# A change to a kernel

A Trainium2 kernel in raw Bass. Each change is traced through the code before it is run; then its result is given, and at the end why.

## The inputs

The reference program's inputs, by name, type and shape:

~~~text
L0_attn_x: float32 [2, 4096, 512]
L0_attn_time_maa_x: float32 [512]
L0_attn_time_maa: float32 [4, 1, 1, 512]
L0_attn_maa_w1: float32 [128, 512]
L0_attn_maa_w2: float32 [4, 32, 512]
L0_attn_decay_w1: float32 [64, 512]
L0_attn_decay_w2: float32 [64, 512]
L0_attn_aaa_w1: float32 [16, 512]
L0_attn_aaa_w2: float32 [16, 512]
L0_attn_kkk_w1: float32 [16, 512]
L0_attn_kkk_w2: float32 [16, 512]
L0_attn_gate_w1: float32 [128, 512]
L0_attn_gate_w2: float32 [128, 512]
L0_attn_ma_w1: float32 [16, 512]
L0_attn_ma_w2: float32 [16, 512]
L0_attn_mk_w1: float32 [16, 512]
L0_attn_mk_w2: float32 [16, 512]
L0_attn_time_decay: float32 [512]
L0_attn_time_faaaa: float32 [512]
L0_attn_time_aaaaa: float32 [512]
L0_attn_time_misc_a: float32 [512]
L0_attn_time_misc_k: float32 [512]
L0_attn_Wr: float32 [512, 512]
L0_attn_Wk: float32 [512, 512]
L0_attn_Wv: float32 [512, 512]
L0_attn_Wo: float32 [512, 512]
L0_attn_ln_w: float32 [512]
L0_attn_ln_b: float32 [512]
L0_ffn_weight_q: int8 [512, 512]
L0_ffn_weight_scale: float32 [512]
L0_ffn_bias: float32 [512]
~~~

## The kernel

This version passes the check below. Parts that the changes do not touch are left out, as marked.

~~~python
from contextlib import ExitStack
import concourse.bass as bass
from concourse import mybir
F32 = mybir.dt.float32
BF16 = mybir.dt.bfloat16
I32 = mybir.dt.int32
ALU = mybir.AluOpType
ACT = mybir.ActivationFunctionType
AX = mybir.AxisListType
P = 128
HS = 32
CHUNK = 32
HALF = CHUNK // 2
TB = 64
# ... lines 15 to 24 left out
def count(i, per_tile, k):
    return i * per_tile + k
def rwkv_ffn_kernel(nc, a, out):
# ... lines 28 to 30 left out
    NC = TB // CHUNK
    G = KB * B * NC
    GS = KB * B
    TOK = B * TB
    W = KB * TOK
    NT = T // TB
    assert TOK == P and W == 512 and C % P == 0
    with ExitStack() as ctx:
        def sb(name, shape, dt=F32):
            return ctx.enter_context(nc.sbuf_tensor(name, shape, dt))
        def sem(name):
            return ctx.enter_context(nc.semaphore(name))
# ... lines 43 to 62 left out
        mask_b = sb("mask_b", [P, 2, CHUNK])
        mask_k = sb("mask_k", [P, 2, CHUNK])
        mask_half = sb("mask_half", [P, CHUNK])
        ident_half = sb("ident_half", [P, HALF])
# ... lines 67 to 81 left out
        XWA, XK, XV, XRG = range(4)
# ... lines 83 to 86 left out
        lnsig = sb("lnsig", [P, W])
        cum = sb("cum", [P, W])
        ga, gma, gmk = sb("ga", [P, W]), sb("gma", [P, W]), sb("gmk", [P, W])
        kraw, kk, sq, rn = (sb(n, [P, W]) for n in ("kraw", "kk", "sq", "rn"))
        kmod = sb("kmod", [P, G, CHUNK])
        kept = sb("kept", [P, W])
        pdec = sb("pdec", [P, G, CHUNK + 1])
        pinv = sb("pinv", [P, G, CHUNK + 1])
        kkp = sb("kkp", [P, G, CHUNK])
        kss = sb("kss", [P, G])
        val = sb("val", [P, W])
        aq = sb("aq", [P, 2, G, CHUNK])
        aq_state = sb("aq_state", [P, 3, G, CHUNK])
        bt, kt = sb("bt", [P, G, CHUNK]), sb("kt", [P, G, CHUNK])
# ... lines 101 to 107 left out
        vT = sb("vT", [P, G, HS])
# ... lines 109 to 111 left out
        qkT = sb("qkT", [P, G, HS])
        rk = sb("rk", [P, G])
        stacked = sb("stacked", [P, 2, G, 2, HS])
        streamed = sb("streamed", [P, 3, 2, G, CHUNK])
        first = sb("first", [P, 6, G, CHUNK])
        pw = sb("pw", [P, G, 2, CHUNK])
        pt = in_spare(G)
        te = in_spare(G)
        km = spare[:, spare_used[0]:spare_used[0] + 3 * G * CHUNK].rearrange("p (j g t) -> p j g t", j=3, t=CHUNK)
        bt2, kt2 = (in_spare(2 * G).rearrange("p (g h) t -> p g h t", h=2) for _ in range(2))
        tx = sb("tx", [P, G, CHUNK])
# ... lines 123 to 125 left out
        rkv = sb("rkv", [P, W])
# ... lines 127 to 138 left out
        fb = [ctx.enter_context(nc.psum_tensor(f"bank{n}", [P, 512], F32)) for n in range(4)]
        bank_a, bank_b = (ctx.enter_context(nc.psum_tensor(f"bank_{n}", [P, 1024], F32)) for n in "ab")
        MIX_BANK = (1, 3, 2, 0)
        (x_loaded, res_loaded, stored, mix_loaded, project_loaded, loaded, zeroed, pool_const, const_done, masks_done,
         ffn_done) = (
            sem(n) for n in ("x_loaded", "res_loaded", "stored", "mix_loaded", "project_loaded", "loaded", "zeroed",
                             "pool_const", "const_done", "masks_done", "ffn_done"))
        (p_xT, p_lo, p_xm, p_hid, p_hg, p_z, p_gates, p_k, p_v, p_r) = (
            sem(f"p_{n}") for n in "xT lo xm hid hg z gates k v r".split())
        (v_st1, v_shift1, v_xx, v_mix, v_xm, v_w, v_cum, v_kk, v_sqT, v_kss, v_ss, v_rn, v_kkn, v_a, v_b,
         v_wm, v_k, v_q) = (
            sem(f"v_{n}") for n in
            "st1 shift1 xx mix xm w cum kk sqT kss ss rn kkn a b wm k q".split())
        (a_xn, a_carry, a_xT, a_lo, a_hid, a_hg, a_z, a_sig, a_a, a_ma, a_mk, a_k, a_sq, a_lnsig, a_p, a_pinv,
         a_lnss, a_rn, a_ew, a_v) = (
            sem(f"a_{n}") for n in
            "xn carry xT lo hid hg z sig a ma mk k sq lnsig p pinv lnss rn ew v".split())
# ... lines 156 to 167 stand in the diff
            sem(f"v_{n}") for n in "ysqT yvar yrs z1 yg x2 st2 x2n qs q1 q2 ffn".split())
        a_ysq, a_lnv, a_rstd, a_affine, a_qT = (sem(f"a_{n}") for n in "ysq lnv rstd affine qT".split())
        g_z3, g_rs2, g_x2b, g_out = (sem(f"g_{n}") for n in "z3 rs2 x2b out".split())
        x_tiles = a["x"].rearrange("b (n t) c -> n b t c", t=TB)
        out_tiles = out.rearrange("b (n t) c -> n b t c", t=TB)
        def rows(name):
            return a[name].rearrange("(k p) n -> p k n", p=P)
# ... lines 175 to 214 left out
        def quad(h):
            return slice(HS * h, HS * h + HS)
        def two_heads(h):
            return slice(2 * HS * h, 2 * HS * h + 2 * HS)
        def pairs(bank):
            return bank[:].rearrange("p (g j t) -> p g j t", j=2, t=CHUNK)
        RHS, OUT, NEW, SOL = range(4)
        def step_part(part):
            return bank_b[:].rearrange("p (g j t) -> p g j t", j=4, t=CHUNK)[:, :, part, :]
        POWERS = 3
        @block.sync
        def _(sp):
# ... lines 227 to 254 left out
            def move_queries(m):
                sp.wait_ge(g_aqs, count(m, 1, 1))
                sp.wait_ge(p_rhs, count(m, NC, 0))
                for pair in range(2):
                    sp.dma_start(streamed[P // 2:, :, pair], aq_state[two_heads(pair)]).then_inc(queries_moved, 16)
            def move_keys(m):
                sp.wait_ge(v_km, count(m, 1, 1))
                sp.wait_ge(v_klT, count(m, 1, 1))
                sp.wait_ge(p_rhs, count(m, NC, 0))
                for pair in range(2):
                    sp.dma_start(streamed[:P // 2, :, pair], km[two_heads(pair)]).then_inc(keys_moved, 16)
# ... lines 266 to 286 left out
        def _(pool):
# ... lines 288 to 295 left out
            def constants():
# ... lines 297 to 313 left out
                for t in (chunk_reset, pdec, pinv):
# ... lines 315 to 318 left out
                then(pool.memset(chunk_reset[:].rearrange("p (g t) -> p g t", t=CHUNK)[:, :, 0:1], 0.0))
                pool.memset(stacked[:], 0.0).then_inc(v_state, 1)
                pool.memset(xT[:, :, :, 0:1], 0.0).then_inc(const_done, 1)
            def masks():
                then(pool.memset(ident32[:], 0.0))
                for t in (mask_b, mask_k, mask_half):
                    then(pool.memset(t[:], 1.0))
                for h in range(QH):
# ... lines 327 to 331 left out
                    keep(mask_b[q, 0, HALF:], -HALF, 1, 0)
                    keep(mask_b[q, 1, :], 0, -1, 1)
                    keep(mask_half[q, 0:HALF], HALF - 1, -1, 0)
                    keep(mask_half[q, HALF:], -HALF, 1, 0)
                nc.gpsimd.tensor_tensor(ident_half[:], ident32[:, 0:HALF], ident32[:, HALF:],
# ... lines 337 to 339 left out
                nc.gpsimd.tensor_tensor(first[:, 1, :, HALF:], ident_half[:].unsqueeze(1).to_broadcast([P, G, HALF]),
                                        ident_half[:].unsqueeze(1).to_broadcast([P, G, HALF]),
                                        ALU.mult).then_inc(masks_done, 1)
            def by_chunk(t):
                return t[:].rearrange("p (g t) -> p g t", t=CHUNK)
            def mul(out_, in0, in1):
                return nc.gpsimd.tensor_tensor(out_, in0, in1, ALU.mult)
# ... lines 347 to 351 left out
            def mixed_inputs(i, first, last):
                for n in range(first, last + 1):
                    pool.wait_ge(v_xm, count(i, 4, n + 1))
                    add(xm[n][:], xm[n][:], xT[:, :, :, 1:]).then_inc(g_xm, 1)
            def kept_keys(i):
                pool.wait_ge(v_k, count(i, 1, 0))
# ... lines 358 to 368 stand in the diff
            def bonus(m):
                pool.wait_ge(v_q, count(m, 1, 1))
                pool.wait_ge(v_k, count(m, 1, 1))
                mul(qk, aq[:, 1], kt[:]).then_inc(g_qk, 1)
            def weighted_bonus(m):
                pool.wait_ge(v_qkT, count(m, 1, 1))
                by_block = qkT[:].rearrange("p (k n) t -> p k n t", k=KB)
                mul(by_block, by_block, faaaa_T[:].unsqueeze(2).to_broadcast([P, KB, B * NC, HS])).then_inc(g_qkf, 1)
            def bonus_values(m):
                pool.wait_ge(v_rk, count(m, 1, 1))
                mul(qkT[:], vT_raw, rk[:].unsqueeze(2).to_broadcast([P, G, HS])).then_inc(g_rkv, 1)
            def state_queries(m):
# ... lines 381 to 383 left out
                mul(aq_state[:, 0:2], aq[:], whole.unsqueeze(1).to_broadcast([P, 2, G, CHUNK]))
                mul(aq_state[:, 2], ident32[:].unsqueeze(1).to_broadcast([P, G, HS]),
                    whole.to_broadcast([P, G, HS])).then_inc(g_aqs, 1)
            def add_bonus(n):
                pool.wait_ge(a_affine, count(n, 1, 1))
                add(yc[:], yc[:], rkv[:]).then_inc(g_z3, 1)
# ... lines 390 to 399 left out
            def tile_step(i, mix=True, project=True, solve=True, finish=True):
# ... lines 401 to 405 left out
                if project:
                    kept_keys(i)
                if solve:
                    bonus(m)
                if finish:
                    add_bonus(n)
# ... lines 412 to 425 stand in the diff
            tile_step(-1, project=False, solve=False, finish=False)
            masks()
            tile_step(0, solve=False, finish=False)
            pool.wait_ge(masks_done, 1)
            pool.wait_ge(loaded, LOADED)
            pool.wait_ge(ffn_done, 2)
# ... lines 432 to 438 left out
        def _(act):
            def run(out_, in_, func, **kw):
                return nc.scalar.activation(out_, in_, func, **kw)
            def normalised(i):
                act.wait_ge(v_shift1, count(i, 1, 1))
                act.wait_ge(p_lo, count(i, 1, 0))
                run(xn[:], xin[:], ACT.Identity, scale=rs1[:, 1:2], bias=shift1[:]).then_inc(a_xn, 1)
            def front_transposed(i):
                act.wait_ge(g_xm, count(i, 4, 0))
                act.wait_ge(v_mix, count(i, 1, 0))
                run(xT[:, :, :, 0:1], xT[:, :, :, TB:TB + 1], ACT.Copy).then_inc(a_carry, 1)
                act.wait_ge(a_carry, count(i, 1, 1))
                act.wait_ge(p_xT, count(i, 1, 1))
                run(xT[:, :, :, 1:], fb[3][:].rearrange("p (k b t) -> p k b t", k=KB, b=B),
                    ACT.Copy).then_inc(a_xT, 1)
            def low_rank(i):
                act.wait_ge(p_lo, count(i, 1, 1))
                run(lo[:], fb[3][:, 0:TOK], ACT.Tanh).then_inc(a_lo, 1)
            def hidden(i, n):
                act.wait_ge(p_hid, count(i, 2, n + 1))
                if n == 0:
                    run(hid[0][0:LIN, :], fb[3][0:LIN, 0:TOK], ACT.Tanh)
                    run(hid[0][LIN:, :], fb[3][LIN:, 0:TOK], ACT.Identity, bias=one_wa[LIN:, :]).then_inc(a_hid, 1)
                else:
                    run(hid[1][0:HS, :], fb[2][0:HS, 0:TOK], ACT.Tanh)
                    run(hid[1][HS:, :], fb[2][HS:LIN, 0:TOK], ACT.Identity, bias=one_k[HS:LIN, :]).then_inc(a_hid, 1)
            def gate_hidden(i):
                act.wait_ge(p_hg, count(i, 1, 1))
                act.wait_ge(p_g, count(i, 1, 0))
                run(hid[2][:], fb[1][:, 0:TOK], ACT.Tanh).then_inc(a_hg, 1)
            def keys(i):
# ... lines 470 to 478 stand in the diff
                act.wait_ge(v_sqT, count(i, 1, 0))
                if i >= 2:
                    act.wait_ge(v_ysqT, count(i - 2, 1, 1))
                run(sq[:], kk[:], ACT.Square).then_inc(a_sq, 1)
            def a_gate(i):
                act.wait_ge(p_gates, count(i, 1, 1))
                act.wait_ge(v_b, count(i, 1, 0))
                run(ga[:], fb[0][:], ACT.Sigmoid, scale=-1.0).then_inc(a_a, 1)
            def ma_gate(i):
                act.wait_ge(p_gates, count(i, 1, 1))
                run(gma[:], fb[2][:], ACT.Sigmoid, scale=-1.0).then_inc(a_ma, 1)
            def mk_gate(i):
                act.wait_ge(p_gates, count(i, 1, 1))
                run(gmk[:], fb[3][:], ACT.Sigmoid).then_inc(a_mk, 1)
            def log_sigmoid(i):
                act.wait_ge(a_sig, count(i, 1, 1))
                act.wait_ge(v_w, count(i, 1, 0))
                run(lnsig[:], sig[:], ACT.Ln, bias=sig_floor[:]).then_inc(a_lnsig, 1)
# ... lines 497 to 505 stand in the diff
                run(pinv[:, :, 0:CHUNK], cum_c, ACT.Exp, scale=DECAY_SCALE).then_inc(a_pinv, 1)
                run(pdec[:, :, 0:CHUNK], cum_c, ACT.Exp, scale=-DECAY_SCALE).then_inc(a_p, 1)
            def key_decay(i):
                act.wait_ge(v_wm, count(i, 1, 1))
                run(z[:], z[:], ACT.Exp).then_inc(a_ew, 1)
            def values(i):
                act.wait_ge(p_v, count(i, 1, 1))
                act.wait_ge(v_vraw, count(i, 1, 0))
                run(val[:], fb[1][:], ACT.Copy).then_inc(a_v, 1)
# ... lines 515 to 520 stand in the diff
            def solution(m, c):
                act.wait_ge(p_u, count(m, NC, c + 1))
                by_parity(u2, step_part(SOL)).then_inc(a_u, 1)
            def removal_pairs(m):
                act.wait_ge(v_b, count(m, 1, 1))
                act.wait_ge(p_sb, count(m, 1, 0))
                act.wait_ge(keys_moved, count(m, 32, 0))
                by_parity(bt2, bt[:]).then_inc(a_b2, 1)
            def key_pairs(m):
                act.wait_ge(v_k, count(m, 1, 1))
                act.wait_ge(p_sk, count(m, 1, 0))
                by_parity(kt2, kt[:]).then_inc(a_k2, 1)
            def value_pairs(m):
                act.wait_ge(v_vT, count(m, 1, 1))
                act.wait_ge(p_rhs, count(m, NC, 0))
                for pair in range(2):
                    for h in range(2):
                        ins = run(stacked[:P // 2, pair, :, h, :], vT[two_heads(pair)], ACT.Identity,
                                  scale=parity[two_heads(pair), h:h + 1])
                ins.then_inc(a_vT2, 1)
            def outputs(m, c):
                act.wait_ge(v_state, count(m, NC, c + 2))
                act.wait_ge(v_z1, count(m, 1, 0))
                run(y_sb[:].rearrange("p (g c t) -> p g c t", c=NC, t=CHUNK)[:, :, c, :],
                    step_part(OUT), ACT.Copy).then_inc(a_y, 1)
            def output_gate(m):
                act.wait_ge(p_g, count(m, 1, 1))
                act.wait_ge(v_yg, count(m, 1, 0))
                run(gate[:], fb[2][:], ACT.Copy).then_inc(a_g, 1)
            def squared_heads(n):
                act.wait_ge(a_y, count(n, NC, NC))
                act.wait_ge(v_ysqT, count(n, 1, 0))
                act.wait_ge(v_sqT, min(count(n + 1, 1, 1), NT))
                run(ysq[:], y_sb[:], ACT.Square).then_inc(a_ysq, 1)
            def exp_tables():
                nc.scalar.preload_act_table_set("natural_log_exp_and_others")
            def log_variance(n):
                act.wait_ge(v_yvar, count(n, 1, 1))
                run(gn_var[:], gn_var[:], ACT.Ln, scale=1.0 / HS, bias=gn_eps[:]).then_inc(a_lnv, 1)
            def inverse_deviation(n):
                act.wait_ge(a_lnv, count(n, 1, 1))
                run(gn_var[:], gn_var[:], ACT.Exp, scale=-0.5).then_inc(a_rstd, 1)
            def head_affine(n):
                act.wait_ge(v_z1, count(n, 1, 1))
                for k in range(KB):
                    c = slice(k * TOK, (k + 1) * TOK)
                    ins = run(yc[:, c], yc[:, c], ACT.Identity, scale=ln_w[:, k:k + 1], bias=ln_b[:, k:k + 1])
                ins.then_inc(a_affine, 1)
            def quantised(n):
                act.wait_ge(p_qT, count(n, 1, 1))
                run(qT[:], fb[1][:].bitcast(BF16)[:, 0:W].rearrange("p (k t) -> p k t", k=KB),
                    ACT.Copy).then_inc(a_qT, 1)
            def tile_step(i, mix=True, project=True, solve=True, finish=True):
# ... lines 574 to 581 left out
                    keys(i)
                if finish:
                    squared_heads(n)
                if project:
                    ma_gate(i)
                    a_gate(i)
# ... lines 588 to 598 stand in the diff
                if finish:
                    head_affine(n)
                if solve:
                    value_pairs(m)
                if project:
                    log_sigmoid(i)
# ... lines 605 to 607 left out
                    power(m, 2)
                if project:
                    values(i)
                if mix:
                    front_transposed(j)
                if project:
# ... lines 614 to 623 stand in the diff
                    gate_hidden(i)
                if finish:
                    quantised(n)
                if mix:
                    hidden(j, 0)
                    hidden(j, 1)
# ... lines 630 to 642 left out
        def _(dve):
            V = nc.vector
            def tt(out_, in0, in1, op):
                return V.tensor_tensor(out_, in0, in1, op)
            def by_chunk(t):
                return t[:].rearrange("p (g t) -> p g t", t=CHUNK)
# ... lines 649 to 657 stand in the diff
                dve.wait_ge(g_rs1, count(i, 1, 1))
# ... lines 659 to 667 stand in the diff
                                                 ALU.mult, ALU.add)
                ins.then_inc(v_mix, 1)
            def mixed_inputs(i, first, last):
                for n in range(first, last + 1):
                    dve.wait_ge(p_xm, count(i, 1, 1))
                    g = (1, 2, 3, 0)[n]
                    bank = fb[MIX_BANK[n]]
                    for k in range(KB):
                        ins = V.scalar_tensor_tensor(
                            xm[n][:, k], bank[:, k * TOK:(k + 1) * TOK].rearrange("p (b t) -> p b t", b=B),
                            maa[:, g, k:k + 1], xx[:, k], ALU.add, ALU.mult)
                    ins.then_inc(v_xm, 1)
            def removal_keys(i):
                dve.wait_ge(p_gates, count(i, 1, 1))
                dve.wait_ge(a_k, count(i, 1, 1))
                tt(kk[:], fb[1][:], kraw[:], ALU.subtract).then_inc(v_kk, 1)
            def decay_sums(i):
# ... lines 685 to 747 stand in the diff
                dve.wait_ge(p_sk, count(m, 1, 1))
                dve.wait_ge(keys_moved, count(m, 32, 0))
                tt(km[:, 0:2].rearrange("p j g t -> p g j t"), pairs(bank_b), mask_k[:].unsqueeze(1).to_broadcast([P, G, 2, CHUNK]),
                   ALU.mult).then_inc(v_km, 1)
            def power(m, k):
                dve.wait_ge(p_pw, count(m, POWERS, k + 1))
                dve.wait_ge(a_pw, count(m, POWERS, k + 1))
                V.transpose(pt, pairs(bank_a)[:, :, 0, :]).then_inc(v_ptT, 1)
                before = first[:, 1] if k == 0 else pw[:, :, 1, :]
                tt(pw[:, :, 1, :], pairs(bank_a)[:, :, 1, :], before, ALU.add).then_inc(v_sums, 1)
            def half_inverse(m):
                dve.wait_ge(p_t4, count(m, 1, 1))
                tt(te[:, :, HALF:], bank_a[:, 0:G * CHUNK].rearrange("p (g t) -> p g t", t=CHUNK)[:, :, 0:HALF],
# ... lines 761 to 777 stand in the diff
                dve.wait_ge(p_rhs, count(m, NC, c + 1))
                V.transpose(rhs_sb[:], step_part(RHS)).then_inc(v_rhs, 1)
            def update_state(m, c):
                dve.wait_ge(p_s, count(m, NC, c + 1))
                for h in range(QH):
                    to = stacked[quad(2 + h % 2), h // 2, :, h % 2, :].rearrange("p (g c) t -> p g c t", c=NC)
                    ins = V.transpose(to[:, :, 1 - c, :], step_part(NEW)[quad(h)])
                ins.then_inc(v_state, 1)
            def bonus_sums(m):
                dve.wait_ge(g_qkf, count(m, 1, 1))
                V.tensor_reduce(rk[:], qkT[:], AX.X, ALU.add).then_inc(v_rk, 1)
            def bonus_rows(m):
                dve.wait_ge(g_qk, count(m, 1, 1))
                V.transpose(qkT[:], qk).then_inc(v_qkT, 1)
            def bonus(m):
# ... lines 793 to 806 stand in the diff
                dve.wait_ge(g_z3, count(n, 1, 1))
                dve.wait_ge(a_g, count(n, 1, 1))
                tt(yc[:], yc[:], gate[:], ALU.mult).then_inc(v_yg, 1)
            def residual(n):
# ... lines 811 to 835 stand in the diff
                dve.wait_ge(p_ffn, count(n, 1, 1))
                V.scalar_tensor_tensor(o_sb[:], fb[1][:], qs[:, 1:2], ffn_scale[:], ALU.mult,
                                       ALU.mult).then_inc(v_ffn, 1)
            def tile_step(i, mix=True, project=True, solve=True, finish=True):
# ... lines 840 to 864 stand in the diff
                    scores_k(m)
                if finish:
                    gate_heads(n)
                if project:
                    decay_sums(i)
                if solve:
# ... lines 871 to 905 stand in the diff
            dve.wait_ge(mix_loaded, MIX_LOADED)
            tile_step(-1, project=False, solve=False, finish=False)
            tile_step(0, solve=False, finish=False)
            dve.wait_ge(loaded, LOADED)
            V.tensor_copy(w_ffn[:], w_ffn_int[:, :, :, 0]).then_inc(ffn_done, 1)
            dve.wait_ge(ffn_done, 1)
            V.memset(te, 0.0)
            V.transpose(faaaa_T[:], faaaa[:].unsqueeze(2).to_broadcast([P, KB, HS])).then_inc(ffn_done, 1)
# ... lines 914 to 921 left out
        def _(pe):
# ... lines 923 to 939 left out
            def step_systems(c):
                return systems([(j, j * NC + c) for j in range(GS)])
            def step_pairs(c):
                return head_pairs([(j, j * NC + c) for j in range(GS)])
            def both(t):
                return t.rearrange("p h t -> p (h t)")
            def transposed_input(i):
                pe.wait_ge(a_xn, count(i, 1, 1))
                pe.wait_ge(a_mk, count(i, 1, 0))
                for k in range(KB):
                    ins = nc.tensor.transpose(fb[3][:, k * TOK:(k + 1) * TOK], xn[:, k * P:(k + 1) * P], ident[:])
                ins.then_inc(p_xT, 1)
            def low_rank(i):
                pe.wait_ge(v_mix, count(i, 1, 1))
                full(fb[3], w_maa1, mix, [0]).then_inc(p_lo, 1)
            def mixed_inputs(i):
                pe.wait_ge(a_lo, count(i, 1, 1))
                pe.wait_ge(a_hg, count(i, 1, 0))
                pe.wait_ge(v_q, count(i, 1, 0))
                pe.wait_ge(a_sig, count(i, 1, 0))
                if i >= 2:
                    pe.wait_ge(a_g, count(i - 2, 1, 1))
                if i >= 3:
                    pe.wait_ge(v_x2, count(i - 3, 1, 1))
                for o in range(KB):
                    for n in (XWA, XK, XV, XRG):
                        g = quad((1, 2, 3, 0)[n])
                        ins = mm(fb[MIX_BANK[n]][:, o * TOK:(o + 1) * TOK], w_maa2[g, o * P:(o + 1) * P], lo[g, :],
                                 start=True, stop=True)
                ins.then_inc(p_xm, 1)
            def hidden(i, n):
                x, w = ((xm[XWA], w_hwa), (xm[XK], w_hk))[n]
                pe.wait_ge(g_xm, count(i, 4, n + 1))
                pe.wait_ge(v_xm, count(i, 4, n + 2))
                full(fb[(3, 2)[n]], w, x, [0]).then_inc(p_hid, 1)
            def keys(i, blocks):
                if blocks[0] == 0:
                    pe.wait_ge(g_xm, count(i, 4, XK + 1))
                    pe.wait_ge(v_xm, count(i, 4, XRG + 1))
                ins = full(fb[0], w_k, xm[XK], blocks)
                if blocks[-1] == KB - 1:
                    ins.then_inc(p_k, 1)
            def gates(i):
                pe.wait_ge(a_hid, count(i, 2, 2))
                pe.wait_ge(a_k, count(i, 1, 1))
# ... lines 985 to 987 left out
                for o in range(KB):
                    for n in (AAA, MA, KKK, MK):
                        bank = fb[(0, 2, 1, 3)[n]]
# ... lines 991 to 995 left out
            def decay_gate(i):
                pe.wait_ge(a_a, count(i, 1, 1))
                second(fb[0], w_dec2, hid[0], range(KB)).then_inc(p_z, 1)
            def queries(i, blocks):
                if blocks[0] == 0:
                    pe.wait_ge(g_xm, count(i, 4, XRG + 1))
                    pe.wait_ge(a_ma, count(i, 1, 1))
                ins = full(fb[2], w_r, xm[XRG], blocks)
                if blocks[-1] == KB - 1:
                    ins.then_inc(p_r, 1)
            def gate_hidden(i):
                pe.wait_ge(a_v, count(i, 1, 1))
                full(fb[1], w_gate1, xm[XRG], [0]).then_inc(p_hg, 1)
            def values(i, blocks):
                if blocks[0] == 0:
                    pe.wait_ge(g_xm, count(i, 4, XV + 1))
                    pe.wait_ge(v_kk, count(i, 1, 1))
                ins = full(fb[1], w_v, xm[XV], blocks)
                if blocks[-1] == KB - 1:
                    ins.then_inc(p_v, 1)
            def output_gate(m):
                pe.wait_ge(a_hg, count(m, 1, 1))
                pe.wait_ge(v_q, min(count(m + 1, 1, 1), NT))
                second(fb[2], w_gate2, hid[2], range(KB)).then_inc(p_g, 1)
            def scores(bank, keys_):
                for n, g, q in head_pairs([(g, g) for g in range(G)]):
                    ins = mm(bank[q, 64 * n:64 * n + 64], both(keys_[q, g]),
                             aq[q, :, g], start=True, stop=True)
                return ins
            def scores_b(m):
                pe.wait_ge(v_q, count(m, 1, 1))
                pe.wait_ge(a_b2, count(m, 1, 1))
                pe.wait_ge(v_t, count(m, 1, 0))
                scores(bank_a, bt2).then_inc(p_sb, 1)
            def scores_k(m):
                pe.wait_ge(a_k2, count(m, 1, 1))
                pe.wait_ge(a_y, count(m, NC, 0))
# ... lines 1033 to 1039 stand in the diff
                for n, g, q in ALL:
                    ins = mm(bank_a[q, 64 * n:64 * n + 64], pt[q, g, :],
                             first[q, 0:2, g] if k == 0 else both(pw[q, g]), start=True, stop=True)
                ins.then_inc(p_pw, 1)
            def half_inverse(m):
                pe.wait_ge(v_sums, count(m, POWERS, POWERS))
                pe.wait_ge(v_ptT, count(m, POWERS + 1, POWERS + 1))
                for n, g, q in ALL:
                    ins = mm(bank_a[q, CHUNK * n:CHUNK * (n + 1)], pt[q, g, :], pw[q, g, 1, :], start=True, stop=True)
                ins.then_inc(p_t4, 1)
            def inverse(m):
                pe.wait_ge(v_teT, count(m, 1, 1))
                pe.wait_ge(v_t4, count(m, 1, 1))
                for n, g, q in ALL:
                    ins = mm(bank_a[q, HALF * n:HALF * (n + 1)], pt[q, g, :], pw[q, g, 1, HALF:], start=True, stop=True)
                ins.then_inc(p_t, 1)
            def from_values_and_state(m, c):
# ... lines 1057 to 1061 left out
                if c == 1:
                    pe.wait_ge(a_y, count(m, NC, 1))
                pe.wait_ge(v_state, count(m, NC, c + 1))
                for j in range(GS):
                    g = j * NC + c
                    for pair in range(2):
                        ins = mm(bank[two_heads(pair), 4 * CHUNK * j:4 * CHUNK * j + 3 * CHUNK],
# ... lines 1069 to 1071 left out
            def solve_step(m, c):
                bank = bank_b
                pe.wait_ge(v_t, count(m, 1, 1))
                pe.wait_ge(v_rhs, count(m, NC, c + 1))
                for j, g, q in step_systems(c):
                    ins = mm(bank[q, 4 * CHUNK * j + 3 * CHUNK:4 * CHUNK * (j + 1)], tx[q, g, :], rhs_sb[q, j, :],
                             start=False, stop=True, skip_group_check=True)
                ins.then_inc(p_u, 1)
            def from_solutions(m, c):
                bank = bank_b
                own = 2 + 2 * (m % 2)
                if c == 0:
                    pe.wait_ge(v_blT, count(m, 1, 1))
                pe.wait_ge(a_u, count(m, NC, c + 1))
                for j, g, q in step_pairs(c):
                    ins = mm(bank[q, 4 * CHUNK * j + CHUNK:4 * CHUNK * j + 3 * CHUNK], both(u2[q, j]),
                             first[q, own:own + 2, g], start=False, stop=True,
                             skip_group_check=True)
                ins.then_inc(p_s, 1)
            def project_out(n, blocks):
# ... lines 1092 to 1094 left out
                for k in blocks:
                    ins = mm(fb[0][:], yc[:, k * TOK:(k + 1) * TOK], w_o[:, k, :], start=(k == 0), stop=(k == KB - 1))
                if blocks[-1] == KB - 1:
                    ins.then_inc(p_o, 1)
            def quantised(n):
                pe.wait_ge(v_q2, count(n, 1, 1))
                pe.wait_ge(v_xm, min(count(n + 3, 4, XWA + 1), 4 * NT))
                pe.wait_ge(a_hg, min(count(n + 2, 1, 1), NT))
                for k in range(KB):
                    ins = nc.tensor.transpose(fb[1][:].bitcast(BF16)[:, k * TOK:(k + 1) * TOK],
                                              q_bf[:, k * P:(k + 1) * P], ident_bf[:])
                ins.then_inc(p_qT, 1)
            def feed_forward(n):
                pe.wait_ge(a_qT, count(n, 1, 1))
                for k in range(KB):
                    ins = mm(fb[1][:], qT[:, k, :], w_ffn[:, k, :], start=(k == 0), stop=(k == KB - 1))
                ins.then_inc(p_ffn, 1)
            def tile_step(i, mix=True, project=True, solve=True, finish=True):
# ... lines 1113 to 1169 left out
                if mix:
                    mixed_inputs(j)
# ... lines 1172 to 1223 left out
~~~

## The check

Each version is built for the chip and then run in the instruction-level simulator with its race detector on. The run must end, and the outputs must be finite and agree with the reference within bounds. A version can fail by a data race, a semaphore race, a deadlock, NaN or inf, wrong values, a read of memory that it has not written, or a refusal by the build. The simulator fills memory that was never written with NaN and refuses most reads of bytes that still belong to an earlier tile.

## Change 1, to the kernel above

~~~diff
--- before.py
+++ after.py
@@ -156,12 +156,13 @@
         g_rs1, g_xm, g_keep, g_kp, g_kz, g_kkp = (sem(f"g_{n}") for n in "rs1 xm keep kp kz kkp".split())
         (p_sb, p_sk, p_pw, p_t4, p_t, p_rhs, p_u, p_s, p_g) = (
             sem(f"p_{n}") for n in "sb sk pw t4 t rhs u s g".split())
-        (v_vraw, v_vsum, v_vT, v_qkT, v_rk, v_blT, v_klT, v_pm, v_km, v_e, v_ptT, v_sums, v_te, v_t4, v_tx,
+        (v_vraw, v_vsum, v_vT, v_qkT, v_rk, v_blT, v_klT, v_pm, v_km, v_ptT, v_sums, v_te, v_t4,
          v_teT, v_t, v_rhs, v_state, v_rkv) = (
             sem(f"v_{n}") for n in
-            "vraw vsum vT qkT rk blT klT pm km e ptT sums te t4 tx teT t rhs state rkv".split())
+            "vraw vsum vT qkT rk blT klT pm km ptT sums te t4 teT t rhs state rkv".split())
         a_pw, a_u, a_y, a_g, a_b2, a_k2, a_vT2 = (sem(f"a_{n}") for n in "pw u y g b2 k2 vT2".split())
         g_qk, g_qkf, g_rkv, g_aqs = (sem(f"g_{n}") for n in "qk qkf rkv aqs".split())
+        a_e, a_tx = sem("a_e"), sem("a_tx")
         keys_moved, queries_moved = (sem(f"{n}_moved") for n in ("keys", "queries"))
         p_o, p_qT, p_ffn = (sem(f"p_{n}") for n in "o qT ffn".split())
         (v_ysqT, v_yvar, v_yrs, v_z1, v_yg, v_x2, v_st2, v_x2n, v_qs, v_q1, v_q2, v_ffn) = (
@@ -358,11 +359,15 @@
                 pool.wait_ge(a_a, count(i, 1, 1))
                 pool.wait_ge(a_ma, count(i, 1, 1))
                 mul(kept[:], ga[:], gma[:]).then_inc(g_keep, 1)
-            def undecayed(i):
+            def keys_undecayed(i):
                 pool.wait_ge(a_pinv, count(i, 1, 1))
+                pool.wait_ge(a_k, count(i, 1, 1))
                 mul(kmod[:], by_chunk(kraw), pinv[:, :, 1:]).then_inc(g_kp, 1)
+            def removals_undecayed(i):
+                pool.wait_ge(a_pinv, count(i, 1, 1))
                 pool.wait_ge(v_kkn, count(i, 1, 1))
                 mul(kkp[:], by_chunk(kk), pinv[:, :, 1:]).then_inc(g_kkp, 1)
+            def keys_weighted(i):
                 pool.wait_ge(g_kp, count(i, 1, 1))
                 pool.wait_ge(a_ew, count(i, 1, 1))
                 mul(kmod[:], kmod[:], by_chunk(z)).then_inc(g_kz, 1)
@@ -412,14 +417,19 @@
                 if solve:
                     weighted_bonus(m)
                 if project:
-                    undecayed(i)
+                    keys_undecayed(i)
+                    removals_undecayed(i)
+                    keys_weighted(i)
                 if solve:
                     bonus_values(m)
                 if finish:
                     norm2_rstd(n)
                     residual_bias(n)
                 if mix:
-                    mixed_inputs(j, XWA, XRG)
+                    mixed_inputs(j, XWA, XWA)
+                    mixed_inputs(j, XK, XK)
+                    mixed_inputs(j, XV, XV)
+                    mixed_inputs(j, XRG, XRG)
                 if finish:
                     finish_rows(n)
             constants()
@@ -470,9 +480,11 @@
                 act.wait_ge(p_k, count(i, 1, 1))
                 act.wait_ge(g_kp, count(i, 1, 0))
                 run(kraw[:], fb[0][:], ACT.Copy, scale=-1.0).then_inc(a_k, 1)
+            def decay_raw(i):
+                act.wait_ge(p_z, count(i, 1, 1))
+                run(z[:], fb[0][:], ACT.Copy).then_inc(a_z, 1)
             def decay_gate(i):
                 act.wait_ge(p_z, count(i, 1, 1))
-                run(z[:], fb[0][:], ACT.Copy).then_inc(a_z, 1)
                 run(sig[:], fb[0][:], ACT.Sigmoid).then_inc(a_sig, 1)
             def squares(i):
                 act.wait_ge(v_kk, count(i, 1, 1))
@@ -497,9 +509,10 @@
             def log_squares(i):
                 act.wait_ge(v_ss, count(i, 1, 1))
                 run(kss[:], kss[:], ACT.Ln, scale=SS_SCALE).then_inc(a_lnss, 1)
-            def exponentials(i):
+            def key_deviation(i):
                 act.wait_ge(a_lnss, count(i, 1, 1))
                 run(kss[:], kss[:], ACT.Exp, scale=-0.5, bias=ss_shift[:]).then_inc(a_rn, 1)
+            def exponentials(i):
                 act.wait_ge(v_cum, count(i, 1, 1))
                 cum_c = cum[:].rearrange("p (g t) -> p g t", t=CHUNK)
                 act.wait_ge(g_aqs, count(i, 1, 0))
@@ -515,6 +528,18 @@
             def power(m, k):
                 act.wait_ge(p_pw, count(m, POWERS, k + 1))
                 run(pw[:, :, 0, :], pairs(bank_a)[:, :, 0, :], ACT.Copy).then_inc(a_pw, 1)
+            def crossing(m):
+                act.wait_ge(p_sb, count(m, 1, 1))
+                act.wait_ge(v_sums, count(m, POWERS, 0))
+                run(first[:, 1, :, 0:HALF], pairs(bank_a)[:, :, 0, HALF:], ACT.Identity,
+                    scale=mask_half[:, 0:1]).then_inc(a_e, 1)
+            def inverse_blocks(m):
+                act.wait_ge(v_t4, count(m, 1, 1))
+                act.wait_ge(p_u, count(m, NC, 0))
+                for a in range(2):
+                    c = slice(a * HALF, (a + 1) * HALF)
+                    ins = run(tx[:, :, c], pw[:, :, 1, HALF:], ACT.Identity, scale=mask_half[:, a * HALF:a * HALF + 1])
+                ins.then_inc(a_tx, 1)
             def by_parity(out_, in_):
                 run(out_[:, :, 0, :], in_, ACT.Identity, scale=parity[:, 0:1])
                 return run(out_[:, :, 1, :], in_, ACT.Identity, scale=parity[:, 1:2])
@@ -588,11 +613,13 @@
                     squares(i)
                     mk_gate(i)
                 if solve:
+                    crossing(m)
                     power(m, 0)
                 if finish:
                     log_variance(n)
                     inverse_deviation(n)
                 if project:
+                    decay_raw(i)
                     decay_gate(i)
                 if solve:
                     power(m, 1)
@@ -614,10 +641,12 @@
                     log_squares(i)
                     exp_tables()
                     key_decay(i)
+                    key_deviation(i)
                     exponentials(i)
                 if mix:
                     low_rank(j)
                 if solve:
+                    inverse_blocks(m)
                     solution(m, 0)
                     output_gate(m)
                 if project:
@@ -649,9 +678,11 @@
             def norm_input(i):
                 dve.wait_ge(x_loaded, count(i, 32, 32))
                 V.bn_stats(bn1[:], xin[:]).then_inc(v_st1, 1)
+            def norm_moments(i):
                 dve.wait_ge(v_st1, count(i, 3, 1))
                 V.memset(rs1[:], 0.0)
                 V.bn_aggr(mv1[:], bn1[:]).then_inc(v_st1, 1)
+            def norm_variance(i):
                 dve.wait_ge(v_st1, count(i, 3, 2))
                 V.tensor_scalar(rs1[:, 0:1], mv1[:, 1:2], LN_EPS, None, ALU.add).then_inc(v_st1, 1)
             def norm_shift(i):
@@ -659,9 +690,10 @@
                 dve.wait_ge(a_xn, count(i, 1, 0))
                 V.scalar_tensor_tensor(shift1[:], mv1[:, 0:1], -1.0, rs1[:, 1:2], ALU.mult,
                                        ALU.mult).then_inc(v_shift1, 1)
-            def shift_mix(i):
+            def shift_difference(i):
                 dve.wait_ge(a_xT, count(i, 1, 1))
                 tt(xx[:], xT[:, :, :, 0:TB], xT[:, :, :, 1:], ALU.subtract).then_inc(v_xx, 1)
+            def shift_mix(i):
                 dve.wait_ge(v_xx, count(i, 1, 1))
                 for k in range(KB):
                     ins = V.scalar_tensor_tensor(mix[:, k], xx[:, k], maa_x[:, k:k + 1], xT[:, k, :, 1:],
@@ -685,63 +717,77 @@
                 dve.wait_ge(a_sig, count(i, 1, 1))
                 V.tensor_tensor_scan(cum[:, ::-1], chunk_reset[:], sig[:, ::-1], 0.0, ALU.mult,
                                      ALU.add).then_inc(v_cum, 1)
-            def key_norm(i):
+            def squares_turned(i):
                 dve.wait_ge(a_sq, count(i, 1, 1))
                 V.transpose(by_chunk(rn), by_chunk(sq)).then_inc(v_sqT, 1)
+            def squares_summed(i):
                 dve.wait_ge(v_sqT, count(i, 1, 1))
                 V.tensor_reduce(kss[:], by_chunk(rn), AX.X, ALU.add).then_inc(v_kss, 1)
+            def squares_floored(i):
                 dve.wait_ge(v_kss, count(i, 1, 1))
                 V.tensor_scalar(kss[:], kss[:], KK_FLOOR, None, ALU.max).then_inc(v_ss, 1)
+            def decay_floor(i):
+                dve.wait_ge(a_lnsig, count(i, 1, 1))
+                dve.wait_ge(a_z, count(i, 1, 1))
+                tt(z[:], z[:], lnsig[:], ALU.min).then_inc(v_w, 1)
             def key_decay(i):
-                dve.wait_ge(a_lnsig, count(i, 1, 1))
-                tt(z[:], z[:], lnsig[:], ALU.min).then_inc(v_w, 1)
                 dve.wait_ge(v_w, count(i, 1, 1))
                 dve.wait_ge(a_mk, count(i, 1, 1))
                 V.scalar_tensor_tensor(z[:], z[:], -0.5, gmk[:], ALU.add, ALU.mult).then_inc(v_wm, 1)
-            def removal_directions(i):
+            def key_norm_spread(i):
                 dve.wait_ge(a_rn, count(i, 1, 1))
                 V.transpose(by_chunk(rn), kss[:].unsqueeze(2).to_broadcast([P, G, CHUNK])).then_inc(v_rn, 1)
+            def removal_directions(i):
                 dve.wait_ge(v_rn, count(i, 1, 1))
                 tt(kk[:], kk[:], rn[:], ALU.mult).then_inc(v_kkn, 1)
-            def undecayed(i):
+            def removals_undecayed(i):
                 dve.wait_ge(a_a, count(i, 1, 1))
                 dve.wait_ge(g_kkp, count(i, 1, 1))
                 V.scalar_tensor_tensor(bt[:], by_chunk(ga), -1.0, kkp[:], ALU.add, ALU.mult).then_inc(v_b, 1)
+            def keys_undecayed(i):
                 dve.wait_ge(g_keep, count(i, 1, 1))
                 dve.wait_ge(g_kz, count(i, 1, 1))
                 dve.wait_ge(g_qk, count(i, 1, 0))
                 V.scalar_tensor_tensor(kt[:], by_chunk(kept), -1.0, kmod[:], ALU.add, ALU.mult).then_inc(v_k, 1)
-            def decayed(i):
+            def removals_decayed(i):
                 dve.wait_ge(v_kkn, count(i, 1, 1))
                 dve.wait_ge(a_p, count(i, 1, 1))
                 dve.wait_ge(p_sk, count(i, 1, 0))
                 dve.wait_ge(g_aqs, count(i, 1, 0))
+                tt(aq[:, 0], by_chunk(kk), pdec[:, :, 0:CHUNK], ALU.mult).then_inc(v_a, 1)
+            def queries_decayed(i):
+                dve.wait_ge(p_r, count(i, 1, 1))
+                dve.wait_ge(a_p, count(i, 1, 1))
+                dve.wait_ge(p_sk, count(i, 1, 0))
+                dve.wait_ge(g_aqs, count(i, 1, 0))
                 dve.wait_ge(g_qk, count(i, 1, 0))
-                tt(aq[:, 0], by_chunk(kk), pdec[:, :, 0:CHUNK], ALU.mult).then_inc(v_a, 1)
-                dve.wait_ge(p_r, count(i, 1, 1))
                 tt(aq[:, 1], by_chunk(fb[2]), pdec[:, :, 1:], ALU.mult).then_inc(v_q, 1)
-            def token_major_values(m):
+            def values_turned(m):
                 dve.wait_ge(a_v, count(m, 1, 1))
                 V.transpose(vT_raw, by_chunk(val)).then_inc(v_vraw, 1)
+            def values_summed(m):
                 dve.wait_ge(v_vraw, count(m, 1, 1))
                 V.tensor_reduce(v_sum[:], vT_raw, AX.X, ALU.add).then_inc(v_vsum, 1)
+            def values_centred(m):
                 dve.wait_ge(v_vsum, count(m, 1, 1))
                 dve.wait_ge(a_vT2, count(m, 1, 0))
                 V.scalar_tensor_tensor(vT[:], v_sum[:].unsqueeze(2).to_broadcast([P, G, HS]), -1.0 / HS, vT_raw,
                                        ALU.mult, ALU.add).then_inc(v_vT, 1)
-            def token_major_keys(m):
+            def keys_turned(m):
                 dve.wait_ge(v_k, count(m, 1, 1))
                 dve.wait_ge(p_sk, count(m, 1, 1))
                 dve.wait_ge(keys_moved, count(m, 32, 0))
                 V.transpose(km[:, 2], kt[:]).then_inc(v_klT, 1)
+            def removals_turned(m):
+                dve.wait_ge(v_b, count(m, 1, 1))
+                dve.wait_ge(p_sb, count(m, 1, 1))
                 V.transpose(first[:, 3 + 2 * (m % 2)], bt[:]).then_inc(v_blT, 1)
             def scores_b(m):
                 dve.wait_ge(p_sb, count(m, 1, 1))
                 own = 2 + 2 * (m % 2)
                 tt(first[:, 0:own + 1:own].rearrange("p j g t -> p g j t"), pairs(bank_a), mask_b[:].unsqueeze(1).to_broadcast([P, G, 2, CHUNK]),
                    ALU.mult).then_inc(v_pm, 1)
-                tt(first[:, 1, :, 0:HALF], pairs(bank_a)[:, :, 0, HALF:],
-                   mask_half[:, 0:HALF].unsqueeze(1).to_broadcast([P, G, HALF]), ALU.mult).then_inc(v_e, 1)
+            def scores_turned(m):
                 dve.wait_ge(v_pm, count(m, 1, 1))
                 V.transpose(pt, first[:, 0]).then_inc(v_ptT, 1)
             def scores_k(m):
@@ -761,17 +807,12 @@
                    pw[:, :, 1, 0:HALF], ALU.add).then_inc(v_te, 1)
                 tt(pw[:, :, 1, HALF:], bank_a[:, 0:G * CHUNK].rearrange("p (g t) -> p g t", t=CHUNK)[:, :, HALF:],
                    pw[:, :, 1, HALF:], ALU.add).then_inc(v_t4, 1)
+            def half_turned(m):
                 dve.wait_ge(v_te, count(m, 1, 1))
                 V.transpose(pt, te).then_inc(v_teT, 1)
-                dve.wait_ge(v_t4, count(m, 1, 1))
-                dve.wait_ge(p_u, count(m, NC, 0))
-                tt(tx[:].rearrange("p g (a t) -> p g a t", a=2),
-                   pw[:, :, 1, HALF:].unsqueeze(2).to_broadcast([P, G, 2, HALF]),
-                   mask_half[:].rearrange("p (a t) -> p a t", a=2).unsqueeze(1).to_broadcast([P, G, 2, HALF]),
-                   ALU.mult).then_inc(v_tx, 1)
             def inverse(m):
                 dve.wait_ge(p_t, count(m, 1, 1))
-                dve.wait_ge(v_tx, count(m, 1, 1))
+                dve.wait_ge(a_tx, count(m, 1, 1))
                 tt(tx[:, :, HALF:], bank_a[:, 0:G * HALF].rearrange("p (g t) -> p g t", t=HALF), tx[:, :, HALF:],
                    ALU.add).then_inc(v_t, 1)
             def right_hand_sides(m, c):
@@ -793,14 +834,16 @@
                 dve.wait_ge(g_rkv, count(m, 1, 1))
                 dve.wait_ge(g_z3, count(m, 1, 0))
                 V.transpose(by_chunk(rkv), qkT[:]).then_inc(v_rkv, 1)
-            def head_variance(n):
+            def heads_turned(n):
                 dve.wait_ge(a_ysq, count(n, 1, 1))
                 V.transpose(by_chunk(gn_rstd), by_chunk(ysq)).then_inc(v_ysqT, 1)
+            def head_variance(n):
                 dve.wait_ge(v_ysqT, count(n, 1, 1))
                 V.tensor_reduce(gn_var[:], by_chunk(gn_rstd), AX.X, ALU.add).then_inc(v_yvar, 1)
-            def head_norm(n):
+            def deviation_spread(n):
                 dve.wait_ge(a_rstd, count(n, 1, 1))
                 V.transpose(by_chunk(gn_rstd), gn_var[:].unsqueeze(2).to_broadcast([P, G, CHUNK])).then_inc(v_yrs, 1)
+            def head_norm(n):
                 dve.wait_ge(v_yrs, count(n, 1, 1))
                 tt(yc[:], y_sb[:], gn_rstd[:], ALU.mult).then_inc(v_z1, 1)
             def gate_heads(n):
@@ -811,25 +854,32 @@
                 dve.wait_ge(p_o, count(n, 1, 1))
                 dve.wait_ge(res_loaded, count(n, 32, 32))
                 tt(xres[:], fb[0][:], xres[:], ALU.add).then_inc(v_x2, 1)
+            def residual_stats(n):
                 dve.wait_ge(v_x2, count(n, 1, 1))
                 V.bn_stats(bn2[:], xres[:]).then_inc(v_st2, 1)
+            def residual_moments(n):
                 dve.wait_ge(v_st2, count(n, 3, 1))
                 V.memset(rs2[:], 0.0)
                 V.bn_aggr(mv2[:], bn2[:]).then_inc(v_st2, 1)
+            def residual_variance(n):
                 dve.wait_ge(v_st2, count(n, 3, 2))
                 V.tensor_scalar(rs2[:, 0:1], mv2[:, 1:2], LN_EPS, None, ALU.add).then_inc(v_st2, 1)
-            def quantiser(n):
+            def second_norm(n):
                 dve.wait_ge(g_rs2, count(n, 1, 1))
                 V.tensor_scalar(x2n[:], xres[:], mv2[:, 0:1], rs2[:, 1:2], ALU.subtract, ALU.mult).then_inc(v_x2n, 1)
+            def row_maximum(n):
                 dve.wait_ge(v_x2n, count(n, 1, 1))
                 V.tensor_reduce(qs[:, 0:1], x2n[:], AX.X, ALU.max, apply_absolute_value=True).then_inc(v_qs, 1)
+            def row_scale(n):
                 dve.wait_ge(v_qs, count(n, 3, 1))
                 V.tensor_scalar(qs[:, 1:2], qs[:, 0:1], Q_EPS, 1.0 / 127.0, ALU.max, ALU.mult).then_inc(v_qs, 1)
+            def row_inverse(n):
                 dve.wait_ge(v_qs, count(n, 3, 2))
                 V.reciprocal(qs[:, 2:3], qs[:, 1:2]).then_inc(v_qs, 1)
-            def quantised_rows(n):
+            def scaled_rows(n):
                 dve.wait_ge(v_qs, count(n, 3, 3))
                 V.tensor_scalar(x2n[:], x2n[:], qs[:, 2:3], ROUND, ALU.mult, ALU.add).then_inc(v_q1, 1)
+            def quantised_rows(n):
                 dve.wait_ge(v_q1, count(n, 1, 1))
                 V.tensor_scalar(q_bf[:], x2n[:], ROUND, 127.0, ALU.subtract, ALU.min).then_inc(v_q2, 1)
             def feed_forward(n):
@@ -840,25 +890,35 @@
                 j, m, n = i + 1, i - 1, i - 2
                 if mix:
                     norm_input(j)
+                    norm_moments(j)
+                    norm_variance(j)
                 if finish:
                     right_hand_sides(n, 1)
                     update_state(n, 1)
                 if solve:
                     scores_b(m)
-                if finish:
+                    scores_turned(m)
+                if finish:
+                    heads_turned(n)
                     head_variance(n)
                 if project:
                     removal_keys(i)
                 if solve:
-                    token_major_values(m)
+                    values_turned(m)
+                    values_summed(m)
+                    values_centred(m)
                     power(m, 0)
                 if project:
-                    key_norm(i)
+                    squares_turned(i)
+                    squares_summed(i)
+                    squares_floored(i)
                 if mix:
                     norm_shift(j)
                 if solve:
-                    token_major_keys(m)
-                if finish:
+                    keys_turned(m)
+                    removals_turned(m)
+                if finish:
+                    deviation_spread(n)
                     head_norm(n)
                 if solve:
                     power(m, 1)
@@ -871,35 +931,49 @@
                     bonus_rows(m)
                     power(m, 2)
                 if project:
+                    decay_floor(i)
                     key_decay(i)
                 if mix:
+                    shift_difference(j)
                     shift_mix(j)
                 if solve:
                     half_inverse(m)
+                    half_turned(m)
                     inverse(m)
                 if project:
+                    key_norm_spread(i)
                     removal_directions(i)
-                    decayed(i)
+                    removals_decayed(i)
+                    queries_decayed(i)
                 if solve:
                     right_hand_sides(m, 0)
                     bonus_sums(m)
                 if finish:
                     residual(n)
+                    residual_stats(n)
+                    residual_moments(n)
+                    residual_variance(n)
                 if solve:
                     update_state(m, 0)
                 if finish:
-                    quantiser(n)
-                if finish:
+                    second_norm(n)
+                    row_maximum(n)
+                    row_scale(n)
+                    row_inverse(n)
+                if finish:
+                    scaled_rows(n)
                     quantised_rows(n)
                 if mix:
                     mixed_inputs(j, XWA, XWA)
-                    mixed_inputs(j, XK, XV)
+                    mixed_inputs(j, XK, XK)
+                    mixed_inputs(j, XV, XV)
                 if solve:
                     bonus(m)
                 if mix:
                     mixed_inputs(j, XRG, XRG)
                 if project:
-                    undecayed(i)
+                    removals_undecayed(i)
+                    keys_undecayed(i)
                 if finish:
                     feed_forward(n)
             dve.wait_ge(const_done, 1)
@@ -1033,7 +1107,7 @@
                 scores(bank_b, kt2).then_inc(p_sk, 1)
             def power(m, k):
                 if k == 0:
-                    pe.wait_ge(v_e, count(m, 1, 1))
+                    pe.wait_ge(a_e, count(m, 1, 1))
                 else:
                     pe.wait_ge(v_sums, count(m, POWERS, k))
                 pe.wait_ge(v_ptT, count(m, POWERS + 1, k + 1))
~~~

### Trace

1. The hunks in diff order.
- Semaphores: `v_e` and `v_tx` go; `a_e` and `a_tx` come.
- Pool: `undecayed` splits in three, with an added wait on `a_k`; `mixed_inputs` splits into four calls.
- Scalar: `decay_raw` leaves `decay_gate`; `key_deviation` leaves `exponentials`.
- Scalar: new `crossing` (reads `bank_a` and `mask_half`, writes `first[:, 1, :, 0:HALF]`) and new `inverse_blocks` (reads `pw`, writes `tx`).
- Scalar `tile_step`: `crossing(m)` sits after `mk_gate(i)`; `inverse_blocks(m)` sits before `solution(m, 0)`.
- Vector: many functions split; `scores_b` loses the `first[:, 1]` product; `half_inverse` loses the `tx` product; `inverse` waits `a_tx`; the `aq[:, 1]` and `blT` writes get their own waits.
- Tensor: `power(m, 0)` waits `a_e`.

2. Pool split. `keys_undecayed`, `removals_undecayed` and `keys_weighted` run in the old order with the old waits, plus `a_k`. `mixed_inputs` with (XWA,XWA) through (XRG,XRG) covers n = 0..3, with the same four `g_xm` increments. The stream is unchanged apart from an extra wait on an earlier key copy.

3. Decay and exponentials. `decay_raw` is called directly before `decay_gate`, so `a_z` then `a_sig` is as before. `decay_floor` gains `a_z`. `key_deviation` then `exponentials` gives the old order, so `a_rn` still precedes `a_pinv` and `a_p`.

4. Vector splits. `queries_decayed` repeats `a_p`, `p_sk` and both pool waits, and waits `p_r`. `removals_decayed` loses only `g_qk`, which guards `aq[:, 1]`, and that wait moved with the write. `removals_turned` waits `v_b` and `p_sb`, and comes after `keys_turned` on the in-order queue, so it inherits the old waits. `half_turned` keeps `v_te` before overwriting `pt`. `shift_difference`, the norm pieces and the row pieces are called in sequence, with every chained wait kept.

5. Are the new scalar values right? The old product used `mask_half[:, 0:HALF]` column by column; the new one uses column 0 as a per-partition scale. The mask comes from `keep(mask_half[q, 0:HALF], HALF - 1, -1, 0)`, and the second half from `(-HALF, 1, 0)`. Beside `keep(mask_b[q, 1, :], 0, -1, 1)`, the last argument reads as the free step, here 0. Each half is then constant along its columns: partitions 0..15 of a quadrant for the first, 16..31 for the second. Column 0 and column `HALF` suffice. The body of `keep` is left out. An activation with a `[P, 1]` scale, PSUM or SBUF input and SBUF output is legal.

6. `inverse_blocks`. It waits `v_t4` (count m + 1) and `p_u` at 2m, so the previous tile's `solve_step` reads of `tx` are over. `inverse` waits `a_tx` before reading and adding into `tx[:, :, HALF:]`. The next write of `pw[:, :, 1, :]`, in vector `power(m + 1, 0)`, follows `a_tx` on that queue. Can it deadlock? Ahead of it on the scalar queue stand `key_decay` (`v_wm`), `exponentials` (`v_cum`) and `low_rank(j)` (`p_lo`, from `v_mix`); all those vector producers precede `inverse`. The tensor engine's order of `low_rank(j)` against `solve_step` is left out, so no cycle is shown.

7. `crossing` and its SBUF target. `v_sums` at 3m means all earlier `power` sums are done, so the old `first[:, 1]` is free. The tensor engine waits `a_e` at m + 1 before reading `first[q, 0:2, g]`. The new bytes are ordered.

8. `crossing` and PSUM. Scalar: `act.wait_ge(p_sb, count(m, 1, 1))`, then a read of `pairs(bank_a)[:, :, 0, HALF:]`. Vector: `dve.wait_ge(p_sb, count(m, 1, 1))`, then a `tt` over all of `pairs(bank_a)`. With G = 16 that is 1024 fp32 columns, 4 KiB, two banks, on all partitions. Both engines start from the same increment, and before the change the two readings sat on one engine. The Trainium skill's PSUM page says two engines on the same bank and quadrant collide, reads against reads included. Does some line order them?

9. Middle trip, i with `project` true. Before `crossing(m)` the scalar queue runs `squares(i)`, which waits `v_kk` at i + 1. `removal_keys(i)` increments that, and on the vector queue it stands after `scores_b(m)` and `scores_turned(m)`; the latter waits `v_pm` at m + 1, so the `scores_b` read has completed. So `v_pm` → `v_kk` → `crossing`. Closed for every tile with projection, the first solved tile (i = 1, m = 0) included.

10. Last trip. Solving m = NT - 1 needs i = NT, where tile NT does not exist and `project` has to be false. The drain calls are left out, but `m = i - 1` forces this. Then `squares`, `mk_gate` and `removal_keys` vanish. On the scalar queue `squared_heads(NT - 2)` precedes `crossing(NT - 1)`. Its waits are `a_y`, `v_ysqT` at NT - 2 and `v_sqT` capped at NT. These are met by earlier tiles or by `outputs(n, 1)`, which needs `update_state(n, 1)`, ahead of `scores_b(m)` on the vector queue. None needs `v_pm` of m = NT - 1. The only remaining printed waits are `p_sb` and `v_sums` at 3(NT - 1), from the previous tile.

11. The reverse direction: does `scores_b(NT - 1)` wait `a_e`? It waits `p_sb` alone. `heads_turned(n)`, which waits `a_ysq`, comes after it. So nothing printed orders the scalar read and the vector read of `bank_a`. Elsewhere `outputs` waits `v_state` rather than `p_s`, and vector `power` waits `a_pw`, so same-bank readings by the two engines are kept apart there.

12. Could timing separate them? The vector read of 1024 columns lasts about a microsecond from `p_sb`; the scalar engine has a 512-column square to do after `outputs`. Overlap is possible, and only chance prevents it. Lines 574 to 581 on the scalar queue are left out and could hold a wait that matters; none of the printed scalar functions waits `v_pm`.

13. Weighing. Values, counts and SBUF reuse hold, and no deadlock is shown. The remaining fault is the unordered pair of `bank_a` accesses in the solve step without projection. The forecast is a PSUM bank conflict there, reported as a data race; doubt remains over unseen scalar lines and how strictly two reads are judged.

Verdict before the run: it fails with a data race (chance of passing: 27 in 100).

### Result

The version failed with a data race.

~~~text
PsumBankConflict: PSUM bank conflict (core 0): Activation READ(bank_a) and the earlier DVE READ(bank_a) both use PSUM bank 4, partitions 0-31, and nothing orders them: the earlier instruction is DVE instruction #5507 and engine Activation is only synchronized with DVE instructions through #5506.
Prior Instruction I-22452 : DVE TensorTensor wait:S[p_sb]>=64 out=[dt.float32@first_set:[[3072, 128], [32, 16], [2048, 2], [1, 32]]] in=[dt.float32@bank_a_set:[[1024, 128], [1, 1024]], dt.float32@mask_b_set:[[64, 128], [0, 16], [1, 64]]] op=AluOpType.mult  update:S[v_pm]++1
Current Instruction I-11443 : ACT Activation wait:S[v_sums]>=189 out=[dt.float32@first_set+512:[[3072, 128], [32, 16], [1, 16]]] in=[dt.float32@bank_a_set+16:[[1024, 128], [64, 16], [1, 16]], 0, dt.float32@mask_half_set:[[32, 128], [1, 1]], 0] func=ActivationFunctionType.Identity  update:S[a_e]++1
~~~

## Trying a fix

Steps 10 and 11 found it. DVE #5507 is the `scores_b` read behind `p_sb` >= 64, hence m = 63. Activation's `crossing` read of `bank_a`, behind `v_sums` >= 189 = 3 * 63, is synchronized only through #5506. It must wait for `v_pm`.

~~~diff
--- before.py
+++ after.py
@@ -531,4 +531,5 @@
             def crossing(m):
                 act.wait_ge(p_sb, count(m, 1, 1))
+                act.wait_ge(v_pm, count(m, 1, 1))
                 act.wait_ge(v_sums, count(m, POWERS, 0))
                 run(first[:, 1, :, 0:HALF], pairs(bank_a)[:, :, 0, HALF:], ACT.Identity,
~~~

`v_pm` is incremented by the completed vector read, so `crossing` then reads the banks alone; the tensor engine's next write still waits for `a_e`. Nothing printed before `scores_b(m)` on the vector queue needs `crossing(m)`, and middle trips already had this order through `v_kk`, so a deadlock is unlikely. The remaining risk is a second fault hidden in the last two trips, past the point that the failed run reached. Chance of passing: 91 in 100.

The patched version passed the check.

The run confirms that one wait on `v_pm` orders the pair, and the check found no second fault behind it; the patched version was not run on a chip. The patch cures the fault. It gives up only the overlap of the two `bank_a` reads in the last solved tile. Both engines still share the work as the change intended, and the `p_sb` wait left in `crossing` is now implied by `v_pm`.

## Why change 1 failed

The deciding rule is in the message: two engines use one bank and quadrant and nothing orders them, reads against reads included; the Trainium skill's PSUM page says that at the same time they collide. Before the change both products stood in `scores_b` on the Vector engine, so no two engines met there. On a chip, by that page, reads that overlap raise an error and mostly return wrong data; not run.

The trace in hindsight. The forecast was right. Steps 8 to 11 decided it: the shared `p_sb` start, the ordering through `v_kk` while projecting, and its loss in the last solve. Step 2 missed one added wait: `removals_undecayed` also waits `a_pinv`, harmlessly, since `keys_undecayed` has waited for the same count just before it on that queue.

Step 10 rested on drain calls left out and step 12 on left-out scalar lines. The result settles both doubts of step 13: no unseen line orders the pair for this tile, and two reads count as a conflict.

To carry over. When one of two PSUM accesses, reads included, moves to another engine and both touch the same bank and quadrant, check that the two are ordered by a completion increment, also in the drain tiles, where waits from skipped stages that ordered them by accident vanish.
